# A change to a kernel

A Trainium2 kernel in raw Bass. Each change is traced through the code before it is run; then its result is given, and at the end why.

## The inputs

From the reference program:

~~~python
kernel_name = 'mk_lm_tower_d1_tok_ids768_r4_17db94'
~~~

The reference program's inputs, by name, type and shape:

~~~text
x: int32 [16, 512]
L0_tok_wte: float32 [50257, 192]
L0_tok_W_proj: float32 [512, 192]
L0_tok_ln_w: float32 [192]
L0_tok_ln_b: float32 [192]
L0_tok_W_val: float32 [512, 192]
L0_tok_W_out: float32 [192, 512]
L0_tok_trace0: float32 [8, 64, 64]
L0_attn_w_qkv: float32 [192, 576]
L0_attn_w_out: float32 [192, 192]
L0_ffn_w_fc: float32 [768, 192]
L0_ffn_b_fc: float32 [768]
L0_ffn_w_proj: float32 [192, 768]
L0_ffn_b_proj: float32 [192]
L0_ffn_alpha_e: float32 [3]
L0_ffn_alpha_r: float32 [3]
~~~

## The kernel

This version passes the check below. Parts that the changes do not touch are left out, as marked.

~~~python
from contextlib import ExitStack
import numpy as np
import concourse.bass as bass
from concourse import mybir
F32 = mybir.dt.float32
BF16 = mybir.dt.bfloat16
F32R = mybir.dt.float32r
I32 = mybir.dt.int32
ACT = mybir.ActivationFunctionType
ALU = mybir.AluOpType
AX_X = mybir.AxisListType.X
P = 128
B, S, D = 16, 512, 192
C = D // 2
CH = 8
TS = S // CH
LAG = 2
NG = TS // 4
NR = NG // 2
TH, TD = 8, 64
NH, HD = 12, 16
NT = S // P
HID, HC = 768, 6
EPS = 1e-5
DECAY = 0.99
UPDATE = 0.1 / (B * (S - LAG))
SCALE = float(D) ** -0.5
EMBED = [96, 144, 192]
RATIO = [2, 3, 4]
QPARTS = [0, 0, 1, 0, 1, 2]
KPARTS = [0, 1, 0, 2, 1, 0]
ST = 6 * HD
MAXIMA = NH * NT
STEPS = 24
LATE_MAX_AT = 0
H0_AT = (1, 2)
KEYS_AT = (3, 4)
NORM_AT = (5, 6)
PROJECT_AT = (8, 10, 11, 12)
LAST_SUMS_AT = 9
SUMS_AT = (13, 21)
HEADS_AT = (14, 15)
OUT_AT = (16, 19)
EARLY_MAX_AT = 17
VALUES_AT = (6, 10, 14, 18, 22)
LAST_VALUES_AT = 1
MAX_AT = [(int(s != KEYS_AT[0]), int(s in VALUES_AT + (LAST_VALUES_AT,)), int(s in VALUES_AT + (LAST_VALUES_AT,)),
           int(s in H0_AT + PROJECT_AT + OUT_AT), int(s in PROJECT_AT + (SUMS_AT[1] - 2,))) for s in range(STEPS)]
assert sum(sum(counts) for counts in MAX_AT) == MAXIMA
MAX_ALONE = [(0, 0, 0, 2, 2) if s in PROJECT_AT else (0, 0, 0, 0, 16 * (abs(s - EARLY_MAX_AT) == 1))
             for s in range(STEPS)]
LOTS = [(0, 8), (8, NH)]
# ... lines 53 to 55 left out
MIX_STEPS = 17 + 9 + 1
RSQRT_SEED = 0x5F3759DF
NEWTON = 3
RSQRT_STEPS = 1 + 3 * NEWTON
def wait(eng, sem, value):
    if not (isinstance(value, int) and value <= 0):
        eng.wait_ge(sem, value)
def wait_apart(eng, sem, value, passed):
    wait(eng, sem, value)
    if not isinstance(value, int):
        eng.sem_inc(passed, 1)
def tower(nc, ids, wte, wpT, wvT, wpN, woT, t0T, lnw, lnb, wqk, wout, w0T, bfc, w1T, bproj,
          al_e, al_r, out):
    lnx_d = nc.dram_tensor("lnx_d", [B, C, 2, S], F32).ap()
    parts_d = nc.dram_tensor("parts_d", [3, 4 * C, S], BF16).ap()
    h0_d = nc.dram_tensor("h0_d", [B, P, NT * D], F32).ap()
    y_d = nc.dram_tensor("y_d", [B, P, NT * D], F32).ap()
    with ExitStack() as top:
        places = {}
        def sb(name, shape, dt, ctx=top):
            places[name] = -(-nc.sbuf_base // 32) * 32
            return ctx.enter_context(nc.sbuf_tensor(name, shape, dt))
        def sem(name):
            return top.enter_context(nc.semaphore(name))
        ps = top.enter_context(nc.psum_tensor("ps", [P, 8, 512], F32))
        ident = sb("ident", [P, P], F32)
        M = sb("M", [C, 2, D], F32)
# ... lines 83 to 117 left out
        def step(dve, ins):
            chain[0] += 1
            ins.then_inc(v_mix, 1)
            dve.wait_ge(v_mix, chain[0])
        def mix_rooms(dve):
            for room in (c0[:, :, :], c1[:, :, :], c0b[:, :], c1b[:, :]):
                step(dve, dve.memset(room, 0.0))
        def mix_start(dve):
            dve.wait_ge(d_al, 32)
            for i in range(3):
                step(dve, dve.tensor_scalar(a[:, 3 * i:3 * i + 3], ar[:, :], ae[:, i:i + 1], None, ALU.mult))
            dve.wait_ge(g_mask, 12)
            step(dve, dve.tensor_scalar(ema[:, :], a[0:C, :], em[:, 0:1], None, ALU.mult))
            for ij in range(9):
                step(dve, dve.tensor_scalar(hma[:, ij, :], hm[:, ij, :], a[:, ij:ij + 1], None, ALU.mult))
        def mix(dve, ij):
            i, j = ij // 3, ij % 3
            e, h = EMBED[i], RATIO[j] * EMBED[i]
            dve.tensor_scalar(c0[:, 0, 0:h], c0[:, 0, 0:h], a[0:C, ij:ij + 1], None, ALU.add)
            if i:
                upper = a[0:C, ij:ij + 1] if i == 2 else ema[:, ij:ij + 1]
                dve.tensor_scalar(c0[:, 1, 0:h], c0[:, 1, 0:h], upper, None, ALU.add)
            for k in range((h + P - 1) // P):
                dve.tensor_scalar(c1[:, k, 0:e], c1[:, k, 0:e], hma[:, ij, k:k + 1], None, ALU.add)
            dve.tensor_tensor(c0b[:, :], c0b[:, :], hma[:, ij, :], ALU.add)
            step(dve, dve.tensor_scalar(c1b[:, 0:e], c1b[:, 0:e], a[:, ij:ij + 1], None, ALU.add))
        def mix_end(dve):
            dve.wait_ge(d_ffn, 16 * 4)
            dve.tensor_tensor(w0[:, :, :], w0[:, :, :], c0[:, :, :], ALU.mult)
            dve.tensor_tensor(w1[:, :, :], w1[:, :, :], c1[:, :, :], ALU.mult)
            dve.tensor_tensor(b0[:, :], b0[:, :], c0b[:, :], ALU.mult)
            step(dve, dve.tensor_tensor(b1[:, :], b1[:, :], c1b[:, :], ALU.mult))
        with ExitStack() as ph:
            tok = sb("tok", [P, TS + LAG, D], F32, ph)
            xn = sb("xn", [P, 2, 4, D + 2], F32, ph)
            idx = sb("idx", [P, TS], I32, ph)
            keeps = sb("keeps", [P, B], F32, ph)
            keep = sb("keep", [P, 1], F32, ph)
            st = sb("st", [P, 8, 6], F32, ph)
            mv = [sb(f"mv{k}", [P, 8, 2], F32, ph) for k in range(2)]
            ve = [sb(f"ve{k}", [P, 8], F32, ph) for k in range(2)]
            rstd = [sb(f"rstd{k}", [P, 8], F32, ph) for k in range(2)]
            newt = sb("newt", [P, 8], F32, ph)
            zero = sb("zero", [P, D], F32, ph)
            wqk_s = sb("wqk_s", [C, 2, 2 * D], F32, ph)
            wp = sb("wp", [C + 1, 2, TH * TD], F32, ph)
            wv = sb("wv", [C, 2, TH * TD], F32, ph)
            wpn = sb("wpn", [2 * TD, TH // 2, D], F32, ph)
            wo = sb("wo", [TD, TH, D], F32, ph)
            t0 = sb("t0", [TD, TH, TD], F32, ph)
            lw = sb("lw", [C, 2], F32, ph)
            lb = sb("lb", [C, 2], F32, ph)
            bcol = sb("bcol", [C, 2, C + 1], F32, ph)
            G = sb("G", [C + 1, 2, D], F32, ph)
            U = sb("U", [C, 2, TH * TD], F32, ph)
            trace = sb("trace", [TD, TH, TD], F32, ph)
            X = sb("X", [2 * TD, TH // 2, D], F32, ph)
            gath = [sem(f"gath{k}") for k in range(4)]
# ... lines 176 to 188 left out
            v_wp = sem("v_wp")
            t_m = sem("t_m")
            c_m = sem("c_m")
            lnx = wide[0:C, :].rearrange("p (c n) -> p c n", c=2)
            tr = [[ps[0:C, 2 * k + c, :].rearrange("p (t q) -> p t q", t=4) for c in range(2)] for k in range(2)]
            G_ps = [ps[0:C, 4, 0:D], ps[0:C + 1, 5, 0:D]]
            trace_ps = ps[0:TD, 6, :].rearrange("p (h q) -> p h q", h=TH)
            X_ps = ps[:, 0:TH // 2, 0:D]
            M_ps = ps[0:C, 4:6, 0:D]
            def tile_of(t):
                return tok[:, bass.ds(t, 1), :].rearrange("p o f -> p (o f)")
            block = ph.enter_context(nc.Block())
            @block.sync
            def _(sp):
                sp.dma_start(idx[:, :], ids).then_inc(d_idx, 16)
                for to, of in ((lw[:, :], lnw), (lb[:, :], lnb), (wp[0:C, :, :], wpT), (wv[:, :, :], wvT),
                               (wpn[:, :, :], wpN), (wo[:, :, :], woT), (t0[:, :, :], t0T), (wqk_s[:, :, :], wqk),
                               (wout_s[:, :, :], wout)):
                    sp.dma_start(to, of).then_inc(d_const, 16)
                for to, of in ((w0[:, :, :], w0T), (w1[:, :, :], w1T), (b0[:, :], bfc),
                               (b1[:, :], bproj.to_broadcast([P, D]))):
                    sp.dma_start(to, of).then_inc(d_ffn, 16)
                sp.dma_start(ae[:, :], al_e.to_broadcast([P, 3])).then_inc(d_al, 16)
                sp.dma_start(ar[:, :], al_r.to_broadcast([P, 3])).then_inc(d_al, 16)
                sp.wait_ge(gath[0], 64)
                sp.dma_start(tok[0:P - 1, TS:TS + LAG, :], tok[1:P, 0:LAG, :]).then_inc(d_tail, 16)
                sp.dma_start(tok[P - 1:P, TS:TS + LAG, :], tok[0:1, 0:LAG, :]).then_inc(d_tail, 16)
                sp.wait_ge(a_ln, 2 * NG)
                sp.dma_start(lnxb[:, :, 1:S], lnx[:, :, 0:S - 1]).then_inc(d_x, 16)
                for b in range(B // 2):
                    sp.dma_start(lnx_d[b, :, :, :], lnx[:, :, b * S:(b + 1) * S]).then_inc(d_lnx[b // 4], 16)
            @block.gpsimd
            def _(pool):
                pool.memset(ident[:, :], 0.0).then_inc(g_const, 1)
                pool.memset(keeps[:, :], 1.0).then_inc(g_const, 1)
                pool.memset(half[:, :], -0.5).then_inc(g_const, 1)
                pool.memset(lnxb[:, :, 0:1], 0.0).then_inc(g_const, 1)
                pool.wait_ge(g_const, 4)
                pool.affine_select(out=ident[:, :], in_=ident[:, :], compare_op=ALU.not_equal, fill=1.0,
                                   base=0, pattern=[[-1, P]], channel_multiplier=1).then_inc(g_const, 1)
                pool.affine_select(out=keeps[:, :], in_=keeps[:, :], compare_op=ALU.not_equal, fill=0.0,
                                   base=-(CH - 1), pattern=[[-CH, B]], channel_multiplier=1).then_inc(g_const, 1)
                pool.wait_ge(d_idx, 16)
                for t in range(TS):
                    if t % 4 == 0:
                        wait(pool, gath[t // 4 % 4], 64 * (t // 16))
                    pool.indirect_dma_start(out=tok[:, t, :], out_offset=None, in_=wte,
                                            in_offset=bass.IndirectOffsetOnAxis(ap=idx[:, t:t + 1], axis=0)
                                            ).then_inc(gath[t // 4 % 4], 16)
                pool.memset(hm[:, :, :], 1.0).then_inc(g_mask, 1)
                pool.wait_ge(g_mask, 1)
                pool.memset(em[:, :], 1.0).then_inc(g_mask, 1)
                pool.wait_ge(g_mask, 2)
                pool.affine_select(out=em[:, :], in_=em[:, :], compare_op=ALU.is_ge, fill=0.0,
                                   base=EMBED[1] - C - 1, pattern=[[0, 1]], channel_multiplier=-1).then_inc(g_mask, 1)
                for ij in range(9):
                    pool.wait_ge(g_mask, 3 + ij)
                    pool.affine_select(out=hm[:, ij, :], in_=hm[:, ij, :], compare_op=ALU.is_ge, fill=0.0,
                                       base=RATIO[ij % 3] * EMBED[ij // 3] - 1, pattern=[[-P, HC]],
                                       channel_multiplier=-1).then_inc(g_mask, 1)
                pool.wait_ge(a_ln, 2 * NG)
                for b in range(B // 2, B):
                    pool.dma_start(lnx_d[b, :, :, :], lnx[:, :, b * S:(b + 1) * S]).then_inc(d_lnx[b // 4], 16)
            @block.scalar
            def _(act):
                act.wait_ge(d_const, 16 * 9)
                with act.Fori(0, NG // 2) as it:
                    for k in range(2):
                        g = 2 * it + k
                        act.wait_ge(t_tr, g + 1)
                        for c in range(2):
                            view = lnx[:, c, :].rearrange("p (q t) -> p t q", t=TS)
                            act.activation(view[:, bass.ds(4 * g, 4), :], tr[k][c], ACT.Identity,
                                           scale=lw[:, c:c + 1], bias=lb[:, c:c + 1]).then_inc(a_ln, 1)
                act.wait_ge(t_m, 1)
                for i in range(2):
                    act.copy(G[0:C + i, i, :], G_ps[i]).then_inc(c_m, 1)
                act.wait_ge(t_m, 2)
                for i in range(2):
                    act.copy(U[:, i, :], ps[0:C, i, :]).then_inc(c_m, 1)
                act.wait_ge(t_m, 4)
                act.copy(X[:, :, :], X_ps).then_inc(c_m, 1)
                act.wait_ge(t_m, 5)
                act.copy(M[:, :, :], M_ps).then_inc(c_m, 1)
            @block.vector
            def _(dve):
                dve.memset(xn[:, :, :, D:D + 1], 1.0).then_inc(v_ch, 1)
                dve.memset(zero[:, :], 0.0).then_inc(v_ch, 1)
                dve.memset(bcol[:, :, :], 0.0).then_inc(v_ch, 1)
                mix_rooms(dve)
                dve.wait_ge(v_ch, 3)
                dve.wait_ge(d_const, 16 * 9)
                dve.tensor_copy(bcol[:, :, C:C + 1], lb[:, :].rearrange("p (c o) -> p c o", o=1)).then_inc(v_bcol, 1)
                dve.wait_ge(t_bw, 1)
                for c in range(2):
                    dve.tensor_scalar(wp[0:C, c, :], wp[0:C, c, :], lw[:, c:c + 1], None, ALU.mult).then_inc(v_wp, 1)
                dve.tensor_copy(wp[C:C + 1, 1, :], ps[C:C + 1, 6, :]).then_inc(v_wp, 1)
# ... lines 286 to 290 left out
                def statistics(r, k, it, i):
                    wait(dve, gath[2 * k + i], 64 * (it + 1))
                    for j in range(4):
                        dve.bn_stats(st[:, 4 * i + j, :], tile_of(8 * r + 4 * i + j)).then_inc(v_st, 1)
                def variances(r, k):
                    wait_apart(dve, v_st, 8 * r + 8, passed)
                    wait_apart(dve, v_xn, 8 * (r - 1), passed)
                    for j in range(8):
                        dve.bn_aggr(mv[k][:, j, :], st[:, j, :]).then_inc(v_ag, 1)
                    dve.wait_ge(v_ag, 8 * r + 8)
                    dve.tensor_scalar(ve[k][:, :], mv[k][:, :, 1], EPS, None, ALU.add).then_inc(v_var, 1)
# ... lines 302 to 323 left out
                def pair(r, k, k_next, it_next):
                    statistics(r + 1, k_next, it_next, 0)
                    normalise(r, k)
                    statistics(r + 1, k_next, it_next, 1)
                    variances(r + 1, k_next)
                    deviations(r + 1, k_next)
# ... lines 330 to 343 left out
                dve.tensor_scalar(tok[:, TS:TS + LAG, :], tok[:, TS:TS + LAG, :], keep[:, 0:1], None,
                                  ALU.mult).then_inc(v_ag, 4)
                normalise(NR - 1, 1)
                mix_start(dve)
                for ij in range(4):
                    mix(dve, ij)
                dve.wait_ge(t_m, 3)
                dve.scalar_tensor_tensor(out=trace[:, :, :], in0=trace_ps, scalar=UPDATE, in1=t0[:, :, :],
                                         op0=ALU.mult, op1=ALU.add).then_inc(c_m, 1)
                for ij in range(4, 9):
                    mix(dve, ij)
            @block.tensor
            def _(pe):
                pe.wait_ge(v_bcol, 1)
                for c in range(2):
                    last = pe.matmul(ps[0:C + 1, 6, :], bcol[:, c, :], wp[0:C, c, :], start=(c == 0), stop=(c == 1))
                last.then_inc(t_bw, 1)
                pe.matmul(G_ps[0], zero[:, 0:C], zero[:, :], start=True, stop=False).then_inc(t_G, 1)
                pe.matmul(G_ps[1], zero[:, 0:C + 1], zero[:, :], start=True, stop=False).then_inc(t_G, 1)
                pe.wait_ge(g_const, 5)
                def group(g, k):
                    pe.wait_ge(v_xn, 4 * g + 4)
                    wait(pe, a_ln, 2 * (g - 1))
                    for c in range(2):
                        for j in range(4):
                            last = pe.transpose(tr[k][c][:, j, :], xn[:, k, j, c * C:(c + 1) * C], ident[:, :])
                    last.then_inc(t_tr, 1)
                    pe.wait_ge(v_ag, 4 * (g + 2))
                    for j in range(4):
                        later = tile_of(4 * g + j + LAG)
                        pe.matmul(G_ps[0], xn[:, k, j, 0:C], later, start=False, stop=False)
                        last = pe.matmul(G_ps[1], xn[:, k, j, C:D + 1], later, start=False, stop=False)
                    last.then_inc(t_G, 1)
                group(0, 0)
                group(1, 1)
                with pe.Fori(1, NG // 2) as it:
                    group(2 * it, 0)
                    group(2 * it + 1, 1)
                pe.matmul(G_ps[0], zero[:, 0:C], zero[:, :], start=False, stop=True)
                pe.matmul(G_ps[1], zero[:, 0:C + 1], zero[:, :], start=False, stop=True).then_inc(t_m, 1)
                pe.wait_ge(c_m, 2)
                pe.wait_ge(v_wp, 4)
                pe.wait_ge(a_ln, 2 * NG)
                for i in range(2):
                    for c in range(2):
                        last = pe.matmul(ps[0:C, i, :], G[0:C + c, c, i * C:(i + 1) * C], wp[0:C + c, c, :],
                                         start=(c == 0), stop=(c == 1))
                last.then_inc(t_m, 1)
                pe.wait_ge(c_m, 4)
                for h in range(TH):
                    for c in range(2):
                        last = pe.matmul(trace_ps[:, h, :], wv[:, c, h * TD:(h + 1) * TD],
                                         U[:, c, h * TD:(h + 1) * TD], start=(c == 0), stop=(c == 1))
                last.then_inc(t_m, 1)
                pe.wait_ge(c_m, 5)
                for h in range(TH):
                    last = pe.matmul(X_ps[TD * (h % 2):TD * (h % 2 + 1), h // 2, :], trace[:, h, :], wo[:, h, :],
                                     start=True, stop=True)
                last.then_inc(t_m, 1)
                pe.wait_ge(c_m, 6)
                for i in range(2):
                    for h in range(TH // 2):
                        last = pe.matmul(M_ps[:, i, :], wpn[:, h, i * C:(i + 1) * C], X[:, h, :],
                                         start=(h == 0), stop=(h == TH // 2 - 1))
                last.then_inc(t_m, 1)
        h0 = sb("h0", [P, NT, D], F32)
        z = y = sb("z_or_y", [P, NT, D], F32)
# ... lines 411 to 429 left out
        E = wide[:, 0:16 * S].rearrange("p (u j i n) -> p u j i n", u=2, j=4, i=2)
# ... lines 431 to 433 left out
        ROWS = ST + 2
# ... lines 435 to 452 left out
        t_qk, a_exp = sem("t_qk"), sem("a_exp")
        t_pv = sem("t_pv")
        a_o, t_to = sem("a_o"), sem("t_to")
        v_rc, v_nm = sem("v_rc"), sem("v_nm")
# ... lines 457 to 459 left out
        def tiles(room, k):
            return room[:, k * NT * D:(k + 1) * NT * D].rearrange("p (t e) -> p t e", t=NT)
# ... lines 462 to 467 left out
        def over(name, shape, dt, at):
            return nc.alloc_sbuf_tensor_at(name, shape, dt, offset=at)
# ... lines 470 to 492 left out
        def load_sums(sp, n, k):
            wait(sp, f_h, n - 1)
            for to, of in ((hin[k], h0_d), (yin[k], y_d)):
                sp.dma_start(to.rearrange("p t e -> p (t e)"),
                             of[bass.ds(n, 1), :, :].rearrange("o p m -> (o p) m")).then_inc(f_ld[k], 16)
# ... lines 498 to 510 left out
        def ffn_deviations(pool, n):
            pool.wait_ge(f_var, n + 1)
            pool.tensor_tensor(rstd3[:, :], ve3[:, :], half[:, 0:NT], ALU.pow).then_inc(f_rstd, 1)
        def ffn_normalise(dve, n, k):
            dve.wait_ge(f_rstd, n + 1)
            wait(dve, f_zt, 2 * n)
            for t in range(NT):
                dve.tensor_scalar(fz[:, t, :], hs[k][:, t, :], mv3[:, t, 0:1], rstd3[:, t:t + 1],
                                  ALU.subtract, ALU.mult).then_inc(f_z, 1)
        def ffn_transpose(pe, n, c):
            width = (P, D - P)[c]
            if c == 0:
                pe.wait_ge(f_z, NT * n + NT)
                wait(pe, f_zl, 3 * n)
            for t in range(NT):
                last = pe.transpose(ps[0:width, 4 + c, t * P:(t + 1) * P], fz[:, t, c * P:c * P + width], ident[:, :])
            last.then_inc(f_zt, 1)
        def ffn_high(act, n, k, c):
            width = (P, D - P)[c]
            act.wait_ge(f_zt, 2 * n + c + 1)
            if c == 0:
                wait(act, f_up, HC * (n - 1))
            act.copy(zc[k][0:width, c, :], ps[0:width, 4 + c, :]).then_inc(f_zh, 1)
        def ffn_low(dve, n, k):
            half_p = P // 2
            dve.wait_ge(f_zh, 2 * n + 2)
            for to, (at, c) in zip(((half_p, 1), (0, 2), (half_p, 2)), ((0, 0), (half_p, 0), (0, 1))):
                dve.tensor_tensor(zc[k][to[0]:to[0] + half_p, to[1], :], ps[at:at + half_p, 4 + c, :],
                                  zc[k][at:at + half_p, c, :].bitcast(F32), ALU.subtract).then_inc(f_zl, 1)
        attention = ExitStack()
        block = attention.enter_context(nc.Block())
        @block.sync
        def _(sp):
            def load_x(n):
                wait_apart(sp, t_h0, 2 * n, passed)
                sp.dma_start(lnxb[:, :, 1:S], lnx_d[bass.ds(n, 1), :, :, 0:S - 1].rearrange("o p c t -> (o p) c t")
                             ).then_inc(d_x, 16)
            def store_h0(n):
                wait_apart(sp, a_h0, 2 * n + 2, passed)
                sp.dma_start(h0_d[bass.ds(n, 1), :, :].rearrange("o p m -> (o p) m"),
                             h0[:, :, :].rearrange("p t e -> p (t e)")).then_inc(d_h0, 16)
            def store_part(n, r):
                for g in range(3):
                    wait_apart(sp, d_st[g], 192 * n, passed)
                sp.wait_ge((a_hi, v_mid, p_lo)[r], (4, 2, 2)[r] * (n + 1))
                sp.dma_start(parts_d[r, :, :].rearrange("(c p) t -> p c t", p=C),
                             part[r][:, :, :]).then_inc(d_pt[r], 16)
# ... lines 558 to 566 left out
            def load_max(n, par, lot):
                lo, hi = LOTS[lot]
                sp.wait_ge(v_m, 2 * n + lot + 1)
                wait(sp, t_qk, STEPS * (n - 1))
                for r in range(2):
                    sp.dma_start(qs[par][ST + r:ST + r + 1, lo:hi, :], mrow[lot][:, r, :]).then_inc(d_m[lot], 16)
            def store_y(n):
                wait_apart(sp, a_y, 2 * n + 2, passed)
                sp.dma_start(y_d[bass.ds(n, 1), :, :].rearrange("o p m -> (o p) m"),
                             y[:, :, :].rearrange("p t e -> p (t e)")).then_inc(d_y, 16)
            def sequence(b, par, ahead=True, first=False, front=True, last=False):
                load_max(b, par, 1)
                if front:
                    store_h0(b + 2)
                if ahead:
                    load_x(b + 3)
                if front:
                    store_part(b + 2, 0)
                    load_stacks(b + 2, par, 0, 0)
                if not last:
                    load_max(b + 1, 1 - par, 0)
                if front:
                    for r in (1, 2):
                        store_part(b + 2, r)
                    for r in (1, 2):
                        load_stacks(b + 2, par, 0, r)
                if not first:
                    store_y(b - 1)
                if front:
                    for g in (1, 2):
                        for r in range(3):
                            load_stacks(b + 2, par, g, r)
# ... lines 599 to 626 left out
            sp.wait_ge(d_h0, 16)
            sp.wait_ge(d_y, 16)
            load_sums(sp, 0, 0)
            sp.wait_ge(p_w0c, 1)
            for to, at, of, frm, n in W0_PIECES:
                part_w = (w0_hi, w0_lo)[to // 3]
                sp.dma_start(w0c[at:at + n, to, :].bitcast(F32), part_w[frm:frm + n, of, :].bitcast(F32)).then_inc(d_w0c, 16)
            sequence(B - 1, 1, ahead=False, front=False, last=True)
            store_y(B - 1)
            sp.wait_ge(d_h0, 16 * B)
            sp.wait_ge(d_y, 16 * B)
        @block.gpsimd
        def _(pool):
            def norm(n):
                for i in range(2):
                    pool.wait_ge(v_v2, 2 * n + i + 1)
                    pool.tensor_tensor(rstd2[:, 2 * i:2 * i + 2], ve2[:, 2 * i:2 * i + 2], half[:, 0:2],
                                       ALU.pow).then_inc(p_r2, 1)
            def split(n):
                for w in range(2):
                    pool.wait_ge(a_hi, 4 * n + 2 * w + 2)
                    wait(pool, v_mid, 2 * n)
                    pool.tensor_tensor(rest[:, 2 * w:2 * w + 2, :], x[:, 2 * w:2 * w + 2, :],
                                       part[0][:, 2 * w:2 * w + 2, :], ALU.subtract).then_inc(p_rest, 1)
                for w in range(2):
                    pool.wait_ge(v_mid, 2 * n + w + 1)
                    wait(pool, d_pt[2], 16 * n)
                    pool.tensor_tensor(part[2][:, 2 * w:2 * w + 2, :], rest[:, 2 * w:2 * w + 2, :],
                                       part[1][:, 2 * w:2 * w + 2, :], ALU.subtract).then_inc(p_lo, 1)
            pool.memset(ks[0][ST:ROWS, :, :], 1.0).then_inc(g_ones, 1)
            for k in range(2):
                pool.wait_ge(g_ones, 1 + k)
                pool.memset(kaug[k][:, :, :, HD:2 * HD], 1.0).then_inc(g_ones, 1)
            pool.wait_ge(g_ones, 3)
            for n in range(2):
                norm(n)
                split(n)
            for k in range(4):
                pool.wait_ge(d_lnx[k], 64)
            pool.wait_ge(p_lo, 4)
            pool.memset(ks[1][ST:ROWS, :, :], 1.0).then_inc(g_ones, 1)
            pool.wait_ge(g_ones, 4)
            pool.wait_ge(v_mix, MIX_STEPS)
            pool.tensor_copy(w0_hi[:, :, :], w0[:, :, :]).then_inc(p_w0, 1)
            pool.wait_ge(p_w0, 1)
            pool.tensor_tensor(w0_lo[:, :, :], w0[:, :, :], w0_hi[:, :, :].bitcast(F32),
                               ALU.subtract).then_inc(p_w0, 1)
            norm(2)
            split(2)
            with pool.Fori(3, B) as n:
                norm(n)
                split(n)
            pool.wait_ge(t_qk, STEPS * (B - 1))
            pool.memset(w0c[P // 2:P, 4, :].bitcast(F32), 0.0).then_inc(p_w0c, 1)
            pool.wait_ge(p_w0c, 1)
            pool.tensor_copy(w1c[:, :, 0, :], w1[:, :, :]).then_inc(p_w1c, 1)
            pool.wait_ge(p_w1c, 1)
            pool.tensor_tensor(w1c[:, :, 1, :], w1[:, :, :], w1c[:, :, 0, :].bitcast(F32),
                               ALU.subtract).then_inc(p_w1c, 1)
            ffn_deviations(pool, 0)
        @block.scalar
        def _(act):
            def h0_copy(n, i, bank=7):
                act.wait_ge(t_h0, 2 * n + i + 1)
                if i == 0:
                    wait(act, v_z, NT * n)
                    wait(act, d_h0, 16 * n)
                act.copy(h0[:, 2 * i:2 * i + 2, :],
                         ps[:, bank, 0:2 * D].rearrange("p (t e) -> p t e", t=2)).then_inc(a_h0, 1)
            def zh_copy(n, c, bank=7):
                act.wait_ge(t_zt, 2 * n + c + 1)
                wait(act, t_pr, 4 * n)
                act.copy(zT_hi[:, c, :], ps[0:C, bank, :]).then_inc(a_zh, 1)
# ... lines 700 to 708 left out
            def k_copy(n, par, c):
                act.wait_ge(t_kt, 2 * n + c + 1)
                wait(act, t_pv, 6 * (n - 1))
                act.copy(kaug[par][:, :, 6 * c:6 * c + 6, 0:HD],
                         mb[:, 0:NT * C].rearrange("p (t h d) -> p t h d", t=NT, h=6)).then_inc(a_kt, 1)
            def y_copy(n, i):
                act.wait_ge(t_op, 2 * n + i + 1)
                wait(act, d_y, 16 * n)
                act.copy(y[:, 2 * i:2 * i + 2, :],
                         mb[:, 0:2 * D].rearrange("p (t e) -> p t e", t=2)).then_inc(a_y, 1)
            def exp(b, s):
                u = s // 4
                act.wait_ge(t_qk, STEPS * b + s + 1)
                if s % 4 == 0:
                    wait(act, t_pv, 6 * b + u - 1)
                act.activation(E[:, u % 2, s % 4, :, :], ps[:, 2 * (s % 2):2 * (s % 2) + 2, :], ACT.Exp,
                               scale=SCALE).then_inc(a_exp, 1)
            def o_copy(n, g):
                act.wait_ge(t_pv, 6 * n + 2 * g + 2)
                wait(act, t_to, 3 * n + g)
                act.copy(o[:, :], ps[:, 6, :]).then_inc(a_o, 1)
            def aT_copy(n, c):
                act.wait_ge(t_at, 2 * n + c + 1)
                wait(act, t_op, 2 * n)
                act.copy(aT[:, c, :], mb[0:C, :]).then_inc(a_at, 1)
            def sequence(b, par, main=True, first=False, front=True, last=False):
                for s in range(STEPS):
                    if main:
                        exp(b, s)
                        if s in (VALUES_AT[1], VALUES_AT[3]):
                            o_copy(b, s // 8 - 1)
                    if s == LAST_VALUES_AT and not first:
                        o_copy(b - 1, 2)
                    if s in H0_AT and front:
                        h0_copy(b + 2, H0_AT.index(s))
                    if s in KEYS_AT and not last:
                        k_copy(b + 1, 1 - par, KEYS_AT.index(s))
                    if s in NORM_AT and front:
                        zh_copy(b + 2, NORM_AT.index(s))
                    if s in PROJECT_AT and front:
                        x_copy(b + 2, PROJECT_AT.index(s))
                    if s in HEADS_AT and not first:
                        aT_copy(b - 1, HEADS_AT.index(s))
                    if s in OUT_AT and not first:
                        y_copy(b - 1, OUT_AT.index(s))
# ... lines 754 to 768 left out
            sequence(B - 3, 1)
            sequence(B - 2, 0, front=False)
            sequence(B - 1, 1, front=False, last=True)
            o_copy(B - 1, 2)
            for c in range(2):
                aT_copy(B - 1, c)
            for i in range(2):
                y_copy(B - 1, i)
            act.wait_ge(t_pr, 4 * B)
            for c in range(2):
                ffn_high(act, 0, 0, c)
        @block.vector
        def _(dve):
            def norm(n, i):
                dve.wait_ge(a_h0, 2 * n + i + 1)
                for t in (2 * i, 2 * i + 1):
                    dve.bn_stats(st2[:, t, :], h0[:, t, :]).then_inc(v_s2, 1)
                wait_apart(dve, v_s2, NT * n + 2 * i + 2, passed)
                for t in (2 * i, 2 * i + 1):
                    dve.bn_aggr(mv2[:, t, :], st2[:, t, :]).then_inc(v_a2, 1)
                dve.wait_ge(v_a2, NT * n + 2 * i + 2)
                dve.tensor_scalar(ve2[:, 2 * i:2 * i + 2], mv2[:, 2 * i:2 * i + 2, 1], EPS, None,
                                  ALU.add).then_inc(v_v2, 1)
            def normalise(n, i):
# ... lines 793 to 799 left out
            def z_low(n, c, bank=7):
                dve.wait_ge(a_zh, 2 * n + c + 1)
                dve.tensor_tensor(zT_lo[:, c, :], ps[0:C, bank, :], zT_hi[:, c, :].bitcast(F32),
                                  ALU.subtract).then_inc(v_zl, 1)
            def middle(n, w):
                dve.wait_ge(p_rest, 2 * n + w + 1)
                wait(dve, d_pt[1], 16 * n)
                dve.tensor_copy(part[1][:, 2 * w:2 * w + 2, :], rest[:, 2 * w:2 * w + 2, :]).then_inc(v_mid, 1)
            def maxima(n, k):
                dve.wait_ge(t_mx, MAXIMA * n + k + 1)
                if k % (8 * NT) == 0:
                    wait(dve, t_mt, 2 * n - 1 + k // (8 * NT))
                dve.tensor_reduce(mx[:, k % NT, k // NT:k // NT + 1], ps[:, 4 + k % 2, :], AX_X,
                                  ALU.max).then_inc(v_mx, 1)
# ... lines 814 to 821 left out
            def weigh(n, par, g):
                heads = mb[:, :].rearrange("p (t h c) -> p t h c", t=NT, h=4)
                dve.wait_ge(t_to, 3 * n + g + 1)
                dve.reciprocal(recip[:, :, :, :], heads[:, :, :, HD:HD + 1]).then_inc(v_rc, 1)
                dve.wait_ge(v_rc, 3 * n + g + 1)
                wait(dve, t_at, 2 * (n - 1))
                dve.tensor_tensor(at[par][:, :, 64 * g:64 * (g + 1)].rearrange("p t (h d) -> p t h d", h=4),
                                  heads[:, :, :, 0:HD], recip[:, :, :, :].to_broadcast([P, NT, 4, HD]),
                                  ALU.mult).then_inc(v_nm, 1)
            def sequence(b, par, main=True, first=False, front=True, last=False):
                k = 0
                for s in range(STEPS):
                    counts = (MAX_AT if main else MAX_ALONE)[s]
                    for place in range(5):
                        if place == 3 and s == H0_AT[1] and front:
                            norm(b + 2, 0)
                        if place == 4:
                            if s == LATE_MAX_AT and main:
                                max_rows(b, 1)
                            if s == H0_AT[1] + 1 and front:
                                norm(b + 2, 1)
                                if not main:
                                    mix_end(dve)
                                normalise(b + 2, 0)
                                normalise(b + 2, 1)
                            if s in NORM_AT and front:
                                z_low(b + 2, NORM_AT.index(s))
                            if s == LAST_SUMS_AT and not first:
                                weigh(b - 1, 1 - par, 2)
                            if s in (PROJECT_AT[1] + 2, PROJECT_AT[3] + 3) and front:
                                middle(b + 2, (s - PROJECT_AT[1]) // 3)
                            if s in SUMS_AT and main:
                                weigh(b, par, SUMS_AT.index(s))
                            if s == EARLY_MAX_AT and not last:
                                max_rows(b + 1, 0)
                        if not last:
                            for _ in range(counts[place]):
                                maxima(b + 1, k)
                                k += 1
# ... lines 861 to 872 left out
                sequence(2 * it, 0)
                sequence(2 * it + 1, 1)
            sequence(B - 4, 0)
            sequence(B - 3, 1)
            sequence(B - 2, 0, front=False)
            sequence(B - 1, 1, front=False, last=True)
            dve.wait_ge(t_kt, 2 * B)
            ffn_variances(dve, 0, 0)
            ffn_normalise(dve, 0, 0)
            weigh(B - 1, 1, 2)
            ffn_low(dve, 0, 0)
        @block.tensor
        def _(pe):
            def h0_tiles(n, i, t, bank=7):
                if i == 0 and t == 0:
                    pe.wait_ge(d_x, 16 * n + 16)
                for c in range(2):
                    last = pe.matmul(ps[:, bank, t * D:(t + 1) * D],
                                     lnxb[:, c, (2 * i + t) * P:(2 * i + t + 1) * P], M[:, c, :],
                                     start=(c == 0), stop=(c == 1))
                if t == 1:
                    last.then_inc(t_h0, 1)
            def z_transpose(n, c, bank=7):
                pe.wait_ge(v_z, NT * n + NT)
                for t in range(NT):
                    last = pe.transpose(ps[0:C, bank, t * P:(t + 1) * P], z[:, t, c * C:(c + 1) * C], ident[:, :])
                last.then_inc(t_zt, 1)
# ... lines 900 to 907 left out
            def k_transpose(n, c):
                pe.wait_ge(a_x, 4 * n + 4)
                for t in range(NT):
                    last = pe.transpose(mb[:, t * C:(t + 1) * C], x[:, 2 + c, t * P:(t + 1) * P], ident[0:C, 0:C])
                last.then_inc(t_kt, 1)
            def max_scores(n, par, k):
                h, t = k // NT, k % NT
                if k % (4 * NT) == 0:
                    pe.wait_ge(d_st[h // 4], 192 * n + 192)
                wait(pe, v_mx, MAXIMA * n + k - 1)
                pe.matmul(ps[:, 4 + k % 2, :], qs[par][0:ST, h, t * P:(t + 1) * P], ks[par][0:ST, h, :],
                          start=True, stop=True).then_inc(t_mx, 1)
            def max_transpose(n, lot):
                lo, hi = LOTS[lot]
                pe.wait_ge(v_mx, MAXIMA * n + NT * hi)
                for t in range(NT):
                    last = pe.transpose(mb[0:hi - lo, t * P:(t + 1) * P], mx[:, t, lo:hi], ident[:, :])
                last.then_inc(t_mt, 1)
# ... lines 926 to 935 left out
            def values(b, par, u, i):
# ... lines 937 to 946 left out
                if i == 1:
                    last.then_inc(t_pv, 1)
            def o_transpose(n, g):
                pe.wait_ge(a_o, 3 * n + g + 1)
                for t in range(NT):
                    last = pe.transpose(mb[:, t * P:(t + 1) * P], o[:, t * P:(t + 1) * P], ident[:, :])
                last.then_inc(t_to, 1)
            def a_transpose(n, par, c):
                pe.wait_ge(v_nm, 3 * n + 3)
                for t in range(NT):
                    last = pe.transpose(mb[0:C, t * P:(t + 1) * P], at[par][:, t, c * C:(c + 1) * C], ident[:, :])
                last.then_inc(t_at, 1)
            def out_tiles(n, i, t):
                if t == 0:
                    pe.wait_ge(a_at, 2 * n + 2)
                for c in range(2):
                    last = pe.matmul(mb[:, t * D:(t + 1) * D], aT[:, c, (2 * i + t) * P:(2 * i + t + 1) * P],
                                     wout_s[:, c, :], start=(c == 0), stop=(c == 1))
                if t == 1:
                    last.then_inc(t_op, 1)
# ... lines 967 to 970 left out
                    def max_products(place):
                        if not last:
                            for j in range(counts[place]):
                                max_scores(b + 1, 1 - par, k + sum(counts[:place]) + j)
# ... lines 975 to 1059 left out
                        max_transpose(b + 1, 0)
                    if s == SUMS_AT[1] and main:
                        if first:
                            pe.wait_ge(v_m, 2 * b + 3)
                        else:
                            pe.wait_ge(a_y, 2 * b)
                        o_transpose(b, 1)
                    if (s in H0_AT + PROJECT_AT and not front) or (s in OUT_AT and first):
                        max_products(3)
                    max_products(4)
                    k += sum(counts)
            for i in range(2):
                for t in range(2):
                    h0_tiles(0, i, t, bank=4 + i)
            for c in range(2):
                z_transpose(0, c, bank=6 + c)
            for c in range(4):
                for k in range(2):
                    project(0, c, k, bank=c)
            sequence(-1, 1, main=False, first=True)
            pe.wait_ge(g_ones, 4)
            sequence(0, 0, first=True)
            sequence(1, 1)
# ... lines 1083 to 1090 left out
                values(B - 1, 1, 5, i)
            pe.wait_ge(v_nm, 3 * B - 1)
            o_transpose(B - 1, 2)
            for c in range(2):
                wait(pe, a_at, c and 2 * (B - 1) + 1)
                a_transpose(B - 1, 1, c)
            for i in range(2):
                wait(pe, a_y, i and 2 * (B - 1) + 1)
                for t in range(2):
                    out_tiles(B - 1, i, t)
                ffn_transpose(pe, 0, i)
        attention.close()
        block = top.enter_context(nc.Block())
        @block.sync
        def _(sp):
            def store(n, k):
                wait_apart(sp, f_res, NT * n + NT, passed)
                sp.dma_start(out[bass.ds(n, 1), :, :].rearrange("o (t p) e -> p (o t) e", p=P),
                             res[k][:, :, :]).then_inc(f_out[k], 16)
            load_sums(sp, 1, 1)
            load_sums(sp, 2, 0)
            load_sums(sp, 3, 1)
            store(0, 0)
            with sp.Fori(0, B // 2 - 2) as it:
                for k in range(2):
                    load_sums(sp, 2 * it + k + 4, k)
                    store(2 * it + k + 1, 1 - k)
            store(B - 3, 1)
            store(B - 2, 0)
            store(B - 1, 1)
            for k in range(2):
                sp.wait_ge(f_out[k], 16 * (B // 2))
        @block.gpsimd
        def _(pool):
            def residual(n, k):
                wait(pool, f_res, NT * (n - 1))
                for t in range(NT):
                    pool.tensor_tensor(hb[k][:, t, :], hs[k][:, t, :], b1[:, :], ALU.add).then_inc(f_hb, 1)
            def low_act(n, k, m):
                pool.wait_ge(f_act, 2 * (HC * n + m) + 2)
                if m == 0:
                    wait(pool, f_dn, NT * (n - 1))
                pool.tensor_tensor(act_lo[k][:, m, :], act_s[k][:, m, :], act_hi[k][:, m, :].bitcast(F32),
                                   ALU.subtract).then_inc(f_lo, 1)
            def sequence(n, k, ahead=2):
                if ahead > 1:
                    ffn_deviations(pool, n + 2)
                for m in range(HC):
                    low_act(n, k, m)
                if ahead > 0:
                    residual(n + 1, 1 - k)
            residual(0, 0)
            ffn_deviations(pool, 1)
            sequence(0, 0)
            sequence(1, 1)
            with pool.Fori(1, B // 2 - 1) as it:
                sequence(2 * it, 0)
                sequence(2 * it + 1, 1)
            sequence(B - 2, 0, ahead=1)
            sequence(B - 1, 1, ahead=0)
        @block.scalar
        def _(act):
            def gelu(n, k, m):
                act.wait_ge(f_up, HC * n + m + 1)
                if m == 0:
                    wait(act, f_lo, HC * (n - 1))
                bank = ps[:, (2 * k + m) % 4, :]
                act.activation(act_s[k][:, m, :], bank, ACT.Gelu_apprx_tanh, bias=b0[:, m:m + 1]).then_inc(f_act, 1)
                if m == 0:
                    wait(act, f_dn, NT * (n - 1))
                act.activation(act_hi[k][:, m, :], bank, ACT.Gelu_apprx_tanh, bias=b0[:, m:m + 1]).then_inc(f_act, 1)
            def sequence(n, k, last=False):
                for m in range(HC):
                    if m == HC - 1 and not last:
                        for c in range(2):
                            ffn_high(act, n + 1, 1 - k, c)
                    gelu(n, k, m)
            sequence(0, 0)
            sequence(1, 1)
            with act.Fori(1, B // 2 - 1) as it:
                sequence(2 * it, 0)
                sequence(2 * it + 1, 1)
            sequence(B - 2, 0)
            sequence(B - 1, 1, last=True)
        @block.vector
        def _(dve):
            def result(n, k, t):
                dve.wait_ge(f_dn, NT * n + t + 1)
                if t == 0:
                    dve.wait_ge(f_hb, NT * n + NT)
                    wait(dve, f_out[k], 8 * (n - k))
                dve.tensor_tensor(res[k][:, t, :], ps[:, 6 + t % 2, 0:D], hb[k][:, t, :], ALU.add).then_inc(f_half, 1)
                dve.wait_ge(f_half, NT * n + t + 1)
                dve.tensor_tensor(res[k][:, t, :], ps[:, 6 + t % 2, D:2 * D], res[k][:, t, :], ALU.add).then_inc(f_res, 1)
            def sequence(n, k, first=False, norms=True):
                if norms:
                    ffn_variances(dve, n + 2, k)
                if not first:
                    result(n - 1, 1 - k, 0)
                ffn_low(dve, n + 1, 1 - k)
                if not first:
                    for t in range(1, NT):
                        result(n - 1, 1 - k, t)
                if norms:
                    ffn_normalise(dve, n + 2, k)
            ffn_variances(dve, 1, 1)
            ffn_normalise(dve, 1, 1)
            sequence(0, 0, first=True)
            sequence(1, 1)
            with dve.Fori(1, B // 2 - 1) as it:
                sequence(2 * it, 0)
                sequence(2 * it + 1, 1)
            sequence(B - 2, 0, norms=False)
            for n, k in ((B - 2, 0), (B - 1, 1)):
                for t in range(NT):
                    result(n, k, t)
        @block.tensor
        def _(pe):
            def up(n, k, m):
                if m == 0:
                    pe.wait_ge(f_zl, 3 * n + 3)
                wait(pe, f_act, 2 * (HC * n + m - 3))
                for j, (w, z_part) in enumerate(W0_USES):
                    last = pe.matmul(ps[:, (2 * k + m) % 4, :], w0c[:, w, m * P:(m + 1) * P], zc[k][:, z_part, :],
                                     start=(j == 0), stop=(j == len(W0_USES) - 1))
                last.then_inc(f_up, 1)
            def down(n, k, t):
                wait(pe, f_res, NT * n + t - 1)
                bank = ps[:, 6 + t % 2, 0:2 * D]
                for m in range(HC):
                    if t == 0:
                        pe.wait_ge(f_lo, HC * n + m + 1)
                    pe.matmul(bank, act_hi[k][:, m, t * P:(t + 1) * P],
                              w1c[:, m, :, :].rearrange("p a e -> p (a e)"), start=(m == 0), stop=False)
                    last = pe.matmul(bank[:, 0:D], act_lo[k][:, m, t * P:(t + 1) * P], w1c[:, m, 0, :],
                                     start=False, stop=(m == HC - 1))
                last.then_inc(f_dn, 1)
            def sequence(n, k, first=False, last=False):
                for m in range(HC):
                    if m == HC - 1 and not last:
                        for c in range(2):
                            ffn_transpose(pe, n + 1, c)
                    up(n, k, m)
                if not first:
                    for t in range(NT):
                        down(n - 1, 1 - k, t)
            pe.wait_ge(d_w0c, 16 * len(W0_PIECES))
            pe.wait_ge(p_w1c, 2)
            sequence(0, 0, first=True)
            sequence(1, 1)
            with pe.Fori(1, B // 2 - 1) as it:
                sequence(2 * it, 0)
                sequence(2 * it + 1, 1)
            sequence(B - 2, 0)
            sequence(B - 1, 1, last=True)
            for t in range(NT):
                down(B - 1, 1, t)
# ... lines 1248 to 1261 left out
_INS = ['x', 'L0_tok_wte', 'L0_tok_W_proj', 'L0_tok_ln_w', 'L0_tok_ln_b', 'L0_tok_W_val', 'L0_tok_W_out',
        'L0_tok_trace0', 'L0_attn_w_qkv', 'L0_attn_w_out', 'L0_ffn_w_fc', 'L0_ffn_b_fc', 'L0_ffn_w_proj',
        'L0_ffn_b_proj', 'L0_ffn_alpha_e', 'L0_ffn_alpha_r']
def kernel(**inputs):
# ... lines 1266 to 1269 left out
    ins = {k: nc.dram_tensor(k, v.shape, mybir.dt.from_np(v.dtype), kind="ExternalInput").ap()
           for k, v in arrays.items()}
    out = nc.dram_tensor("out", (B, S, D), F32, kind="ExternalOutput").ap()
# ... lines 1273 to 1276 left out
~~~

## The check

Each version is built for the chip and then run in the instruction-level simulator with its race detector on. The run must end, and the outputs must be finite and agree with the reference within bounds. A version can fail by a data race, a semaphore race, a deadlock, NaN or inf, wrong values, a read of memory that it has not written, or a refusal by the build. The simulator fills memory that was never written with NaN and refuses most reads of bytes that still belong to an earlier tile. The race detector takes semaphore waits and drains, with what follows from them, as order. Queue order serves between TensorE's matmuls and transposes, except in the row-tile case below; on another engine it does not order a compute instruction's write after an earlier compute instruction's read, whatever the distance. It also counts as data races, when nothing orders them, two engines on one PSUM bank and 32-partition quadrant, reads included; two matmuls from different row tiles of one tiling mode into one bank and quadrant; and two Pool instructions in which different Q7 cores both read or both write the same 16 partitions, the cores being counted from each operand's start partition. A wait on an engine's compute instruction covers its earlier compute instructions. Most reads of SBUF or PSUM bytes last written under another tensor's name are refused, padding included.

## Change 1, to the kernel above

~~~diff
--- before.py
+++ after.py
@@ -197,9 +197,7 @@
             M_ps = ps[0:C, 4:6, 0:D]
             def tile_of(t):
                 return tok[:, bass.ds(t, 1), :].rearrange("p o f -> p (o f)")
-            block = ph.enter_context(nc.Block())
-            @block.sync
-            def _(sp):
+            def token_sync(sp):
                 sp.dma_start(idx[:, :], ids).then_inc(d_idx, 16)
                 for to, of in ((lw[:, :], lnw), (lb[:, :], lnb), (wp[0:C, :, :], wpT), (wv[:, :, :], wvT),
                                (wpn[:, :, :], wpN), (wo[:, :, :], woT), (t0[:, :, :], t0T), (wqk_s[:, :, :], wqk),
@@ -217,8 +215,7 @@
                 sp.dma_start(lnxb[:, :, 1:S], lnx[:, :, 0:S - 1]).then_inc(d_x, 16)
                 for b in range(B // 2):
                     sp.dma_start(lnx_d[b, :, :, :], lnx[:, :, b * S:(b + 1) * S]).then_inc(d_lnx[b // 4], 16)
-            @block.gpsimd
-            def _(pool):
+            def token_gpsimd(pool):
                 pool.memset(ident[:, :], 0.0).then_inc(g_const, 1)
                 pool.memset(keeps[:, :], 1.0).then_inc(g_const, 1)
                 pool.memset(half[:, :], -0.5).then_inc(g_const, 1)
@@ -249,8 +246,7 @@
                 pool.wait_ge(a_ln, 2 * NG)
                 for b in range(B // 2, B):
                     pool.dma_start(lnx_d[b, :, :, :], lnx[:, :, b * S:(b + 1) * S]).then_inc(d_lnx[b // 4], 16)
-            @block.scalar
-            def _(act):
+            def token_scalar(act):
                 act.wait_ge(d_const, 16 * 9)
                 with act.Fori(0, NG // 2) as it:
                     for k in range(2):
@@ -270,8 +266,7 @@
                 act.copy(X[:, :, :], X_ps).then_inc(c_m, 1)
                 act.wait_ge(t_m, 5)
                 act.copy(M[:, :, :], M_ps).then_inc(c_m, 1)
-            @block.vector
-            def _(dve):
+            def token_vector(dve):
                 dve.memset(xn[:, :, :, D:D + 1], 1.0).then_inc(v_ch, 1)
                 dve.memset(zero[:, :], 0.0).then_inc(v_ch, 1)
                 dve.memset(bcol[:, :, :], 0.0).then_inc(v_ch, 1)
@@ -352,8 +347,7 @@
                                          op0=ALU.mult, op1=ALU.add).then_inc(c_m, 1)
                 for ij in range(4, 9):
                     mix(dve, ij)
-            @block.tensor
-            def _(pe):
+            def token_tensor(pe):
                 pe.wait_ge(v_bcol, 1)
                 for c in range(2):
                     last = pe.matmul(ps[0:C + 1, 6, :], bcol[:, c, :], wp[0:C, c, :], start=(c == 0), stop=(c == 1))
@@ -537,10 +531,7 @@
             for to, (at, c) in zip(((half_p, 1), (0, 2), (half_p, 2)), ((0, 0), (half_p, 0), (0, 1))):
                 dve.tensor_tensor(zc[k][to[0]:to[0] + half_p, to[1], :], ps[at:at + half_p, 4 + c, :],
                                   zc[k][at:at + half_p, c, :].bitcast(F32), ALU.subtract).then_inc(f_zl, 1)
-        attention = ExitStack()
-        block = attention.enter_context(nc.Block())
-        @block.sync
-        def _(sp):
+        def attention_sync(sp):
             def load_x(n):
                 wait_apart(sp, t_h0, 2 * n, passed)
                 sp.dma_start(lnxb[:, :, 1:S], lnx_d[bass.ds(n, 1), :, :, 0:S - 1].rearrange("o p c t -> (o p) c t")
@@ -635,8 +626,7 @@
             store_y(B - 1)
             sp.wait_ge(d_h0, 16 * B)
             sp.wait_ge(d_y, 16 * B)
-        @block.gpsimd
-        def _(pool):
+        def attention_gpsimd(pool):
             def norm(n):
                 for i in range(2):
                     pool.wait_ge(v_v2, 2 * n + i + 1)
@@ -653,6 +643,7 @@
                     wait(pool, d_pt[2], 16 * n)
                     pool.tensor_tensor(part[2][:, 2 * w:2 * w + 2, :], rest[:, 2 * w:2 * w + 2, :],
                                        part[1][:, 2 * w:2 * w + 2, :], ALU.subtract).then_inc(p_lo, 1)
+            pool.wait_ge(t_m, 5)
             pool.memset(ks[0][ST:ROWS, :, :], 1.0).then_inc(g_ones, 1)
             for k in range(2):
                 pool.wait_ge(g_ones, 1 + k)
@@ -684,8 +675,7 @@
             pool.tensor_tensor(w1c[:, :, 1, :], w1[:, :, :], w1c[:, :, 0, :].bitcast(F32),
                                ALU.subtract).then_inc(p_w1c, 1)
             ffn_deviations(pool, 0)
-        @block.scalar
-        def _(act):
+        def attention_scalar(act):
             def h0_copy(n, i, bank=7):
                 act.wait_ge(t_h0, 2 * n + i + 1)
                 if i == 0:
@@ -777,8 +767,7 @@
             act.wait_ge(t_pr, 4 * B)
             for c in range(2):
                 ffn_high(act, 0, 0, c)
-        @block.vector
-        def _(dve):
+        def attention_vector(dve):
             def norm(n, i):
                 dve.wait_ge(a_h0, 2 * n + i + 1)
                 for t in (2 * i, 2 * i + 1):
@@ -881,8 +870,7 @@
             ffn_normalise(dve, 0, 0)
             weigh(B - 1, 1, 2)
             ffn_low(dve, 0, 0)
-        @block.tensor
-        def _(pe):
+        def attention_tensor(pe):
             def h0_tiles(n, i, t, bank=7):
                 if i == 0 and t == 0:
                     pe.wait_ge(d_x, 16 * n + 16)
@@ -1068,6 +1056,7 @@
                         max_products(3)
                     max_products(4)
                     k += sum(counts)
+            pe.wait_ge(c_m, 7)
             for i in range(2):
                 for t in range(2):
                     h0_tiles(0, i, t, bank=4 + i)
@@ -1099,10 +1088,11 @@
                 for t in range(2):
                     out_tiles(B - 1, i, t)
                 ffn_transpose(pe, 0, i)
-        attention.close()
         block = top.enter_context(nc.Block())
         @block.sync
         def _(sp):
+            token_sync(sp)
+            attention_sync(sp)
             def store(n, k):
                 wait_apart(sp, f_res, NT * n + NT, passed)
                 sp.dma_start(out[bass.ds(n, 1), :, :].rearrange("o (t p) e -> p (o t) e", p=P),
@@ -1122,6 +1112,8 @@
                 sp.wait_ge(f_out[k], 16 * (B // 2))
         @block.gpsimd
         def _(pool):
+            token_gpsimd(pool)
+            attention_gpsimd(pool)
             def residual(n, k):
                 wait(pool, f_res, NT * (n - 1))
                 for t in range(NT):
@@ -1139,6 +1131,7 @@
                     low_act(n, k, m)
                 if ahead > 0:
                     residual(n + 1, 1 - k)
+            pool.wait_ge(t_pv, 6 * B)
             residual(0, 0)
             ffn_deviations(pool, 1)
             sequence(0, 0)
@@ -1150,6 +1143,8 @@
             sequence(B - 1, 1, ahead=0)
         @block.scalar
         def _(act):
+            token_scalar(act)
+            attention_scalar(act)
             def gelu(n, k, m):
                 act.wait_ge(f_up, HC * n + m + 1)
                 if m == 0:
@@ -1174,6 +1169,8 @@
             sequence(B - 1, 1, last=True)
         @block.vector
         def _(dve):
+            token_vector(dve)
+            attention_vector(dve)
             def result(n, k, t):
                 dve.wait_ge(f_dn, NT * n + t + 1)
                 if t == 0:
@@ -1206,6 +1203,8 @@
                     result(n, k, t)
         @block.tensor
         def _(pe):
+            token_tensor(pe)
+            attention_tensor(pe)
             def up(n, k, m):
                 if m == 0:
                     pe.wait_ge(f_zl, 3 * n + 3)
~~~

### Trace

1. The hunks, in order.
 - The token block's five bodies become `token_sync`, `token_gpsimd`, `token_scalar`, `token_vector` and `token_tensor`. The `Block` there goes.
 - The attention bodies become `attention_*`. Their `Block` and `attention.close()` go.
 - `attention_gpsimd` gains `pool.wait_ge(t_m, 5)` before the `ks[0]` memset.
 - `attention_tensor` gains `pe.wait_ge(c_m, 7)` before `h0_tiles(0, ...)`, which writes PSUM banks 4 and 5.
 - The last block calls both functions on each engine before its own code.
 - The FFN Pool body gains `pool.wait_ge(t_pv, 6 * B)` before `residual(0, 0)`, which writes `hb[0]`.
 - No shape, operand or instruction other than the waits changes. Two all-engine joins disappear.

2. Does calling the functions later change what they name? The token tensors `tok`, `xn`, `st`, `wp`, `G`, `X` and the others keep their names in the printed code. Attention uses `st2`, `mv2`, `ve2` and `x`. Helpers such as `norm`, `sequence` and `store` are local to each function. `chain[0]` still counts token steps first, because `token_vector(dve)` is called before `attention_vector(dve)`. The count is 4 for the rooms, 3 + 1 + 9 for the start, 9 mixes and 1 end, 27 in all, which is `MIX_STEPS = 17 + 9 + 1`. The handles are used after `ph` closes, at fixed addresses. No printed line refuses that.

3. Do the new waits complete? `c_m` receives 2 from the G copies, 2 from U, 1 from VectorE's trace (5), 1 from X (6) and 1 from M (7). ScalarE copies M after `act.wait_ge(t_m, 5)`, which TensorE has already signalled when it reaches the new wait. `t_m` counts G, U, trace, X and M, which makes 5. Pool's wait on 5 needs `c_m` 6 and the `a_ln` work, whose gathers Pool issued earlier. For `t_pv`, `values` adds one per `u` at `i == 1`, six per sequence, so 6B = 96 is the final value. TensorE's last values come before `pe.wait_ge(v_nm, 3 * B - 1)`. Pool has by then already issued `ffn_deviations(pool, 0)`, which VectorE needs. No cycle forms.

4. Can Pool's first `ks[0]` memset overwrite token buffers still in use? `t_m` 5 follows TensorE's M matmuls, the last readers of `wpn` and `X`. Before them come `c_m` 6 (the X copy), 5 (VectorE's trace, after all of its `tok` and `xn` work) and the U and G copies. The gathers and the tail DMAs precede VectorE's last uses of `tok`. What may still run is the M copy from PSUM to `M`, `mix(4..8)` on the alpha and mask tensors, and DMAs reading `lnx` in `wide`. None of these is in the printed `ph` list. The suspicion closes at `pool.wait_ge(t_m, 5)`.

5. Can ScalarE, VectorE or SP write attention buffers early? `h0_copy(0, 0)` waits on `t_h0`, which TensorE raises only after `c_m` 7. VectorE's `norm` waits on `a_h0`. The transposes, projections, parts and stacks follow from that chain. VectorE's own earlier reads are covered too: each `mix` ends in `step`, which waits on its own `v_mix` increment. Lines 861 to 872 and 599 to 626 are partly left out, so an unchained first write there cannot be judged.

6. PSUM at the first seam. M_ps is `ps[0:C, 4:6, 0:D]`, read by ScalarE, and `h0_tiles(0, i, t, bank=4 + i)` writes the same banks. The Trainium skill's PSUM page says different engines on one bank and quadrant collide, so this needs order: `pe.wait_ge(c_m, 7)` gives it. Bank 6 held `trace_ps`, read before `c_m` 5. X_ps in banks 0 to 3 was read before `c_m` 6. The `z_transpose` writes to banks 6 and 7 come later still.

7. `wide` holds `lnx` and later `E`. Are the outgoing DMAs finished? Pool waits `pool.wait_ge(d_lnx[k], 64)` for all four, then raises `g_ones` to 4. TensorE waits on `g_ones` 4 before `sequence(0, 0)`, whose scores release the first `exp`. The copy into `lnxb` is waited through `d_x` 16 in `h0_tiles`. These orders rest on DMA semaphores, not on the removed join.

8. Second seam, SP. `load_sums(sp, 1, 1)` has no `f_h` wait because n - 1 is 0. Before it, SP waits on `d_y` 16B, hence `a_y` 2B, hence the final `out_tiles`, hence `v_nm` 3B. VectorE issues that `weigh` after `ffn_normalise(dve, 0, 0)`, which waited on `f_rstd` 1. That increment follows Pool's `w1c` split, so this chain covers Pool's attention body. Only `ffn_transpose(0, 1)`, `ffn_high` and `ffn_low` may remain, all on `fz`, `zc` and banks 4 and 5.

9. Second seam, Pool. `residual(0, 0)` reads `hs[0]`, ready by `f_var` 1, and `b1`, ready by `v_mix` 27, and writes `hb[0]`. After `t_pv` 96 the last readers of `E` and `kaug` are done and all scores have been consumed. `o`, `at`, `aT` and `y` can still be live. The layout lines 462 to 467 are left out, so no overlap with those is shown.

10. Second seam, TensorE and ScalarE. `up(0, 0, 0)` writes bank 0 after `f_zl` 3. The last `exp` readers precede the last `values`, hence `o_transpose` and everything later. Then `gelu` waits on `f_up` 1, which implies that TensorE, VectorE through `ffn_low`, and Pool through `p_w1c` 2 are past attention. One thing is absent from this chain: SP's `d_y` 16B, the end of the store that reads `y`. Is `act_s[0]` or `act_hi[0]` placed over `y`? The placements are left out, and this question stays open without a printed overlap.

11. Second seam, VectorE. `ffn_low(dve, 0, 0)` waited on `f_zh` 2, so ScalarE is past `y_copy`, and TensorE is past its last transpose. `ve3` was read by Pool before `f_rstd` 1, which VectorE already awaited. Banks 6 and 7 are next written by `down(0, ...)` after `f_lo`, which follows `f_act`, behind ScalarE's `y_copy` in its strict FIFO. A VectorE read of those banks ended before `v_nm` 3B. `ffn_transpose(1, c)` waits on `f_zl` 3, so the reads of banks 4 and 5 are over.

12. Semaphore races: `t_m` and `t_pv` are raised by TensorE alone. `c_m` has two raisers, but trace is enabled by `t_m` 3 and X by `t_m` 4, which itself needs `c_m` 5, so each value has one meaning. `f_ld[0]` and `f_ld[1]` keep their order.

13. Weighing. Both seams have explicit chains for every printed access. The riskiest new access is TensorE's write of banks 4 and 5 after ScalarE's M copy, closed by `pe.wait_ge(c_m, 7)`. What remains is a possible data race from an unseen placement: `act_s`, `act_hi` or `hb` over `y` while the final store runs. No printed line shows it. The forecast is that the version passes, with a data race as the main alternative.

Verdict before the run: it passes the check (chance of passing: 66 in 100).

### Result

The version passed the check.

## Why change 1 passed

A near version read memory that it had not written, or went out of bounds:

~~~text
RuntimeError: Attempt to read data for sbuf tensor M (id: 7) accessed memory that's uninitialized
~~~

From that version to this one:

~~~diff
--- before.py
+++ after.py
@@ -644,4 +644,5 @@
                     pool.tensor_tensor(part[2][:, 2 * w:2 * w + 2, :], rest[:, 2 * w:2 * w + 2, :],
                                        part[1][:, 2 * w:2 * w + 2, :], ALU.subtract).then_inc(p_lo, 1)
+            pool.wait_ge(t_m, 5)
             pool.memset(ks[0][ST:ROWS, :, :], 1.0).then_inc(g_ones, 1)
             for k in range(2):
@@ -1056,4 +1057,5 @@
                     max_products(4)
                     k += sum(counts)
+            pe.wait_ge(c_m, 7)
             for i in range(2):
                 for t in range(2):
@@ -1130,4 +1132,5 @@
                 if ahead > 0:
                     residual(n + 1, 1 - k)
+            pool.wait_ge(t_pv, 6 * B)
             residual(0, 0)
             ffn_deviations(pool, 1)
~~~

The moved call puts TensorE's attention code directly behind its token code, with no join of the engines in between. The first `h0_tiles(0, i, t, bank=4 + i)` streams `M[:, c, :]` from SBUF, which ScalarE writes last of all, in `act.copy(M[:, :, :], M_ps).then_inc(c_m, 1)`. The wait already inside `h0_tiles`, `pe.wait_ge(d_x, 16 * n + 16)`, covers only the DMA into `lnxb`.

`pe.wait_ge(c_m, 7)` supplies the order. The counts are G 2, U 2, trace 1, X 1 and M 1, so 7 means that `M` has landed. The same line also keeps `h0_tiles`' writes to banks 4 and 5 behind ScalarE's read of `M_ps` there.

The near version lacks three waits, and its message names `M` as read while uninitialized. The message does not name the instruction; the likely reader is the first `h0_tiles` matmul, and the missing line is the `c_m` wait. The deciding rule comes from the code and the message: a reader on another engine needs a wait, or a join of the engines, that covers the copy. No run shows what omitting only one of the three waits would do.

On a chip. No chip run of this version is shown, and a pass in the simulator leaves that open.

The trace in hindsight. The forecast was right. Step 6 decided it, through `pe.wait_ge(c_m, 7)`, but for PSUM alone: it orders the reuse of banks 4 and 5 and never says that `h0_tiles` also reads `M`, the read that the near version's message reports. Step 3's sum of 7 supplies what closes that read. Steps 5, 9, 10 and 11 rested partly on left-out lines, namely first writes, the `hs` and `act_s` placements, and where `mb` lies. For the checker, the pass settles the open doubt of step 10, `act_s` or `act_hi` over `y` during the last store, and the same doubt about `hb` in step 13.

To carry over. When blocks are merged and their join disappears, list each SBUF tensor and PSUM bank that the next phase's instructions read or write, and check that a wait covers the last producer or reader. A wait on one operand's DMA need not cover the other operand.
